# A change to a kernel

A Trainium2 kernel in Tile for eight cores. Each change is traced through the code before it is run; then its result is given, and at the end why.

## The inputs

From the reference program:

~~~python
kernel_name = 'mk_adaln_d1_jaxref_r8_065c93'
~~~

The reference program's inputs, by name, type and shape, before any split over the cores:

~~~text
L0_attn_hidden_states: bfloat16 [4, 1024, 128]
L0_attn_q_a: bfloat16 [16, 128, 64]
L0_attn_q_b: bfloat16 [16, 64, 8]
L0_attn_k_a: bfloat16 [16, 128, 64]
L0_attn_k_b: bfloat16 [16, 64, 8]
L0_attn_v_w: bfloat16 [128, 128]
L0_attn_v_b: bfloat16 [128]
L0_attn_o_w: bfloat16 [128, 128]
L0_attn_o_b: bfloat16 [128]
L0_ffn_gate_w: bfloat16 [128, 8]
L0_ffn_bias: bfloat16 [8]
L0_ffn_up_w: bfloat16 [8, 128, 512]
L0_ffn_up_b: bfloat16 [8, 512]
L0_ffn_down_w: bfloat16 [8, 512, 128]
L0_ffn_down_b: bfloat16 [8, 128]
L0_ffn_sw_up: bfloat16 [128, 512]
L0_ffn_sb_up: bfloat16 [512]
L0_ffn_sw_down: bfloat16 [512, 128]
L0_ffn_sb_down: bfloat16 [128]
L0_c: bfloat16 [4, 128]
L0_wmod: bfloat16 [128, 768]
~~~

## The kernel

This version passes the check below.

~~~python
import numpy as np
import concourse.bass as bass
import concourse.tile as tile
from concourse import mybir
BF = mybir.dt.bfloat16
F32 = mybir.dt.float32
I32 = mybir.dt.int32
AF = mybir.ActivationFunctionType
OP = mybir.AluOpType
AX = mybir.AxisListType
ET = mybir.EngineType
P = 128
NS = 4
H = 16
NE = 8
SCALE = float(1.0 / np.sqrt(8.0))
def input_shard_spec():
    return {
        "L0_attn_hidden_states": (("core_a", "core_b"), None, None),
        "L0_c": (("core_a", "core_b"), None),
    }
def bank_kinds(hf):
    full = []
    if hf == 1:
        for s in range(4):
            for jp in range(2):
                full.append([(s, 2 * jp, 2, 0, 256, 0, False)])
    b = 4 * hf
    own = []
    for jp in range(2):
        own.append([(b, 2 * jp, 2, 0, 256, 0, True)])
    for jp in range(2):
        own.append([(b + 1, 2 * jp, 2, 64, 192, 0, True), (b + 3, 2 * jp, 2, 192, 64, 384, True)])
    own.append([(b + 2, 0, 4, 128, 128, 0, True)])
    kinds = full[:4] + own + full[4:]
    return kinds
def kernel(tc, ins, outs):
    nc = tc.nc
    I = {k[3:]: v for k, v in ins.items()}
    out = outs[0]
    pid = nc.partition_id()
    par = nc.snap(pid % 2, min_val=0, max_val=1)
    mask_np = np.zeros((2, P, 64), np.float32)
    for c in range(2):
        for j in range(64):
            mask_np[c, : 4 * (j // 2) + 2 * c + j % 2 + 1, j] = 1.0
    mask_d = nc.inline_tensor(mask_np, name="maskc")
    with (
        tc.tile_pool(name="const", bufs=1) as cp,
        tc.tile_pool(name="work", bufs=3) as wp,
        tc.tile_pool(name="pt", bufs=8) as ptp,
        tc.tile_pool(name="small", bufs=4) as sp,
        tc.tile_pool(name="ps", bufs=1, space=bass.MemoryType.PSUM) as ps,
    ):
        def bank(b, shape=(P, 512), dt=F32, nb=1):
            return ps.tile(list(shape), dt, name=f"b{b}", offset=2048 * b, bufs=1, tag=f"b{b}_{nb}")
        mcount = [0]
        def tM(shape=(P, 512), dt=F32):
            mcount[0] += 1
            return bank((7, 4)[mcount[0] % 2], shape, dt)
        ms = tc.manual_schedule(engines={ET.PE, ET.DVE, ET.Activation, ET.Pool})
        ms.__enter__()
        ident = cp.tile([P, P], BF, name="ident")
        nc.gpsimd.memset(ident[:], 0.0)
        nc.gpsimd.affine_select(out=ident[:], in_=ident[:], compare_op=OP.not_equal, fill=1.0, base=0, pattern=[[-1, P]], channel_multiplier=1)
        mhalf = cp.tile([P, 4], F32, name="mhalf")
        nc.gpsimd.memset(mhalf[:], -0.5)
        x_sb = cp.tile([P, 2, 4, P], BF, name="x_sb")
        xv = I["attn_hidden_states"][0].rearrange("(f p i) d -> f p i d", f=2, i=4)
        nc.sync.dma_start(out=x_sb[:, 0], in_=xv[0])
        c_col = cp.tile([P, 1], BF, name="c_col")
        nc.scalar.dma_start(out=c_col[:], in_=I["c"].rearrange("o k -> k o"))
        ka = cp.tile([P, 8, P], BF, name="ka")
        nc.sync.dma_start(out=ka[:], in_=I["attn_k_a"].rearrange("h (a i t) r -> (h a) i (t r)", i=8, t=2))
        wmod = cp.tile([P, 768], BF, name="wmod")
        nc.scalar.dma_start(out=wmod[:], in_=I["wmod"][:, :])
        qa = cp.tile([P, 8, P], BF, name="qa")
        nc.sync.dma_start(out=qa[:], in_=I["attn_q_a"].rearrange("h (a i t) r -> (h a) i (t r)", i=8, t=2))
        qb = cp.tile([P, H, 8], BF, name="qb")
        kb = cp.tile([P, H, 8], BF, name="kb")
        for (t_, nm) in ((kb, "attn_k_b"), (qb, "attn_q_b")):
            for h2 in range(2):
                nc.gpsimd.dma_start(out=t_[64 * h2:64 * h2 + 64], in_=I[nm].rearrange("h r e -> r h e"))
        vaug = [cp.tile([P, 4, H, 32], BF, name=f"vaug{f}") for f in range(2)]
        vw = cp.tile([P, P], BF, name="vw")
        nc.sync.dma_start(out=vw[:], in_=I["attn_v_w"][:, :])
        nc.sync.dma_start(out=x_sb[:, 1], in_=xv[1])
        ow = cp.tile([P, P], BF, name="ow")
        nc.sync.dma_start(out=ow[:], in_=I["attn_o_w"][:, :])
        vb_col = cp.tile([P, 1], BF, name="vb_col")
        nc.sync.dma_start(out=vb_col[:], in_=I["attn_v_b"].rearrange("(k o) -> k o", o=1))
        ob_col = cp.tile([P, 1], BF, name="ob_col")
        nc.sync.dma_start(out=ob_col[:], in_=I["attn_o_b"].rearrange("(k o) -> k o", o=1))
        gate_w = cp.tile([P, NE], BF, name="gate_w")
        nc.sync.dma_start(out=gate_w[:], in_=I["ffn_gate_w"][:, :])
        gbias_row = cp.tile([1, NE], BF, name="gbias_row")
        nc.sync.dma_start(out=gbias_row[:], in_=I["ffn_bias"].rearrange("(o e) -> o e", o=1))
        upw = cp.tile([P, NE + 1, 512], BF, name="upw")
        dnw = cp.tile([P, NE + 1, 4, P], BF, name="dnw")
        nc.sync.dma_start(out=upw[:, NE], in_=I["ffn_sw_up"][:, :])
        nc.sync.dma_start(out=dnw[:, NE], in_=I["ffn_sw_down"].rearrange("(p c) d -> p c d", c=4))
        num_np = np.zeros((1, 2, NE, NE), np.float32)
        num_np[0, 0] = np.arange(NE)[None, :]
        num_np[0, 1] = np.arange(NE)[None, :] < np.arange(NE)[:, None]
        num_d = nc.inline_tensor(num_np, name="numc")
        num = cp.tile([1, 2, NE, NE], F32, name="num")
        nc.sync.dma_start(out=num[:], in_=num_d[:, :])
        upb = cp.tile([P, NE + 1, 4], BF, name="upb")
        nc.sync.dma_start(out=upb[:, 0:NE], in_=I["ffn_up_b"].rearrange("e (p c) -> p e c", c=4))
        nc.sync.dma_start(out=upb[:, NE], in_=I["ffn_sb_up"].rearrange("(p c) -> p c", c=4))
        dnb = cp.tile([NE + 1, P], BF, name="dnb")
        nc.sync.dma_start(out=dnb[0:NE], in_=I["ffn_down_b"][:, :])
        nc.sync.dma_start(out=dnb[NE:NE + 1], in_=I["ffn_sb_down"].rearrange("(o d) -> o d", o=1))
        for e in range(0, NE, 2):
            nc.sync.dma_start(out=upw[:, e:e + 2], in_=I["ffn_up_w"][e:e + 2].rearrange("e d i -> d e i"))
            nc.sync.dma_start(out=dnw[:, e:e + 2], in_=I["ffn_down_w"][e:e + 2].rearrange("e (p c) d -> p e c d", c=4))
        ones = cp.tile([P, P], BF, name="ones")
        nc.vector.memset(ones[:], 1.0)
        Wk = cp.tile([P, P], BF, name="Wk")
        Wq = cp.tile([P, 544], BF, name="Wq")
        nc.vector.memset(Wq[:], 0.0)
        def stats(src, n, between=()):
            between = list(between)
            mv = sp.tile([P, n, 2], F32, name="mv")
            sts = []
            for s in range(n):
                st = sp.tile([P, 6], F32, name="st")
                nc.vector.bn_stats(st[:], src[:, s])
                sts.append(st)
            if between:
                between.pop(0)()
            for s in range(n):
                nc.vector.bn_aggr(mv[:, s], sts[s][:])
                if between:
                    between.pop(0)()
            for f_ in between:
                f_()
            r = sp.tile([P, n], F32, name="rstd")
            nc.gpsimd.tensor_scalar(r[:], mv[:, :, 1], 1e-5, None, OP.add)
            nc.gpsimd.tensor_tensor(r[:], r[:], mhalf[:, 0:n], OP.pow)
            return mv, r
        def normalize(src, n, dst, mv, r):
            for s in range(n):
                nc.vector.tensor_scalar(dst[:, s], src[:, s], mv[:, s, 0:1], r[:, s:s + 1], OP.subtract, OP.mult)
        silu = sp.tile([P, 1], F32, name="silu")
        nc.scalar.activation(silu[:], c_col[:], AF.Tanh, scale=0.5)
        silu3 = cp.tile([P, 3], BF, name="silu3")
        def split_silu(k):
            nc.vector.tensor_copy(silu3[:, k:k + 1], silu[:])
        def rest_silu(k):
            nc.vector.tensor_tensor(silu[:], silu[:], silu3[:, k:k + 1], OP.subtract)
        silu_steps = [
            lambda: nc.vector.tensor_scalar(silu[:], silu[:], 0.5, 0.5, OP.mult, OP.add),
            lambda: nc.vector.tensor_tensor(silu[:], silu[:], c_col[:], OP.mult),
            lambda: split_silu(0), lambda: rest_silu(0), lambda: split_silu(1), lambda: rest_silu(1), lambda: split_silu(2),
        ]
        mod = cp.tile([P, 6], F32, name="mod")
        cap1 = cp.tile([P, 2], F32, name="cap1")
        hT = cp.tile([P, 1024], BF, name="hT")
        kT = [cp.tile([P, 512], BF, name=f"kT{f}") for f in range(2)]
        qT = [cp.tile([P, 4, 256], BF, name=f"qT{f}") for f in range(2)]
        vwT = cp.tile([P, P], BF, name="vwT")
        xh = [cp.tile([P, 4, P], BF, name=f"xh{f}") for f in range(2)]
        def to_hT(f, tp, eng):
            for s in range(4):
                for t in range(2):
                    nc.tensor.transpose(tp[64 * t:64 * t + 64, s], xh[f][:, s, t:128:2], ident[:])
            dst = hT[:, 512 * f:512 * f + 512].rearrange("d (p i) -> d i p", i=4)
            n = 4 // len(eng)
            for k, e_ in enumerate(eng):
                d_, t_ = dst[:, n * k:n * k + n], tp[:, n * k:n * k + n]
                if e_ == "act":
                    nc.scalar.activation(d_, t_, AF.Identity, bias=mod[:, 0:1], scale=cap1[:, 0:1])
                else:
                    nc.vector.tensor_scalar(d_, t_, cap1[:, 0:1], mod[:, 0:1], OP.mult, OP.add)
        def copy(eng, dst, src):
            if eng == "act":
                nc.scalar.copy(dst, src)
            else:
                nc.vector.tensor_copy(dst, src)
        def to_kT(f, pt, eng):
            nc.tensor.matmul(pt[:], Wk[:], hT[:, 512 * f:512 * f + 512], start=True, stop=True)
            copy(eng, kT[f][:], pt[:])
        def to_qT(f, jp, pt, eng):
            own = hT[:, 512 * f:512 * f + 512].rearrange("d (p c i) -> d c p i", c=2, i=2)
            for jj in range(2):
                nc.tensor.matmul(pt[:, 256 * jj:256 * jj + 256], Wq[:, 128 * (2 * jp + jj):128 * (2 * jp + jj) + 128], own[:, bass.ds(par, 1)].rearrange("d c p i -> d (c p) i"), start=True, stop=True)
            copy(eng, qT[f][:, 2 * jp:2 * jp + 2].rearrange("p j q -> p (j q)"), pt[:])
        def to_v(f, pt, eng):
            for s in range(4):
                nc.tensor.matmul(pt[:, 128 * s:128 * s + 128], hT[:, 512 * f + 128 * s:512 * f + 128 * s + 128], vwT[:], start=True, stop=True)
            copy(eng, vaug[f][:, :, :, 0:8], pt[:].rearrange("p (s h e) -> p s h e", s=4, h=H))
        def low_rank_T(a_, pt, eng):
            for i in range(8):
                nc.tensor.transpose(pt[:, i], a_[:, i], ident[:])
            aT = wp.tile([P, P, 8], BF, name="aT")
            n = 8 // len(eng)
            for k, e_ in enumerate(eng):
                copy(e_, aT[:, :, n * k:n * k + n].rearrange("r m i -> r i m"), pt[:, n * k:n * k + n])
            return aT
        def combine(aT, b_, pt):
            for h in range(H):
                for t in range(2):
                    nc.tensor.matmul(
                        pt[64 * t:64 * t + 64, 8 * h:8 * h + 8],
                        aT[64 * t:64 * t + 64, 8 * h:8 * h + 8].rearrange("r a i -> r (a i)"),
                        b_[64 * t:64 * t + 64, h], start=True, stop=True)
        mv, r = stats(x_sb[:, 0], 4, silu_steps)
        mask = cp.tile([P, 64], BF, name="mask")
        nc.gpsimd.dma_start(out=mask[:], in_=mask_d[bass.ds(par, 1)].rearrange("o p j -> p (o j)"))
        nc.gpsimd.memset(vaug[0][:], 1.0)
        aTk = low_rank_T(ka, bank(0, (P, 8, P), BF), ["act"])
        mod_ps = bank(5)
        for k in range(6):
            w = wmod[:, 128 * k:128 * k + 128]
            if k < 2:
                for t in range(2):
                    nc.tensor.matmul(mod_ps[64 * t:64 * t + 64, 3 * k:3 * k + 3], w[:, t:128:2], silu3[:], start=True, stop=True)
            else:
                nc.tensor.matmul(mod_ps[:, 3 * k:3 * k + 3], w, silu3[:], start=True, stop=True)
        nc.vector.tensor_reduce(mod[:], mod_ps[:, 0:18].rearrange("p (k t) -> p k t", t=3), AX.X, OP.add)
        nc.vector.tensor_scalar_add(cap1[:], mod[:, 1:5:3], 1.0)
        aTq = low_rank_T(qa, bank(1, (P, 8, P), BF), ["act"])
        normalize(x_sb[:, 0], 4, xh[0], mv, r)
        wk_ps = bank(2)
        combine(aTk, kb, wk_ps)
        nc.vector.tensor_copy(Wk[:], wk_ps[:, 0:P])
        to_hT(0, bank(6, (P, 4, P), BF), ["dve", "act"])
        wq_ps = bank(3)
        combine(aTq, qb, wq_ps)
        nc.vector.tensor_copy(
            Wq[:, 0:544].rearrange("d (j r) -> d j r", r=136)[:, :, 0:P].rearrange("d j (i jj e) -> d j i jj e", i=4, jj=4)[:, :, :, 0],
            wq_ps[:, 0:P].rearrange("d (i j e) -> d j i e", i=4, j=4))
        to_kT(0, bank(7), "act")
        to_qT(0, 0, bank(5), "dve")
        to_qT(0, 1, bank(6), "act")
        tvb = bank(4, (P, P), BF)
        for t in range(2):
            nc.tensor.transpose(tvb[64 * t:64 * t + 64], vw[:, t:128:2], ident[:])
        nc.vector.tensor_copy(vwT[:], tvb[:])
        mv1, r1 = stats(x_sb[:, 1], 4)
        nc.gpsimd.memset(vaug[1][:], 1.0)
        done_q = []
        def prep1():
            to_hT(1, tM((P, 4, P), BF), ["dve"])
            yield 2
            to_qT(1, 0, tM(), "dve")
            yield
            to_qT(1, 1, tM(), "dve")
            done_q.append(1)
            yield
        def prep1b():
            while not done_q:
                yield
            to_kT(1, tM(), "dve")
            yield
            to_v(1, tM(), "dve")
            yield
        gg = cp.tile([P, 2], F32, name="gg")
        owgT = cp.tile([P, P], BF, name="owgT")
        brow = cp.tile([1, 2, P], BF, name="brow")
        gb_bc = cp.tile([P, P], F32, name="gb_bc")
        rank = cp.tile([1, NE], F32, name="rank")
        def late_consts():
            while not done_q:
                yield -1
            sgn = sp.tile([P, 2], F32, name="sgn")
            m2 = mod[:, 2:6:3]
            nc.vector.scalar_tensor_tensor(gg[:], m2, -1.0, m2, OP.mult, OP.max)
            nc.vector.tensor_scalar(sgn[:], m2, 0.0, 2.0, OP.is_ge, OP.mult)
            nc.vector.tensor_scalar_add(sgn[:], sgn[:], -1.0)
            nc.vector.scalar_tensor_tensor(gg[:], gg[:], 0.25, sgn[:], OP.max, OP.mult)
            yield -1
            be = gbias_row[:].unsqueeze(1).to_broadcast([1, NE, NE])
            bo = gbias_row[:].unsqueeze(2).to_broadcast([1, NE, NE])
            above = sp.tile([1, NE, NE], F32, name="above")
            nc.vector.tensor_tensor(above[:], be, bo, OP.is_equal)
            nc.vector.tensor_tensor(above[:], above[:], num[:, 1], OP.mult)
            more = sp.tile([1, NE, NE], F32, name="more")
            nc.vector.tensor_tensor(more[:], be, bo, OP.is_gt)
            nc.vector.tensor_tensor(above[:], above[:], more[:], OP.add)
            nc.vector.tensor_reduce(rank[:], above[:], AX.X, OP.add)
            nc.vector.tensor_scalar(rank[:], rank[:], -1.0, 8.0, OP.mult, OP.add)
            yield -1
            owg = cp.tile([P, P], BF, name="owg")
            nc.vector.tensor_scalar(owg[:], ow[:], gg[:, 0:1], None, OP.mult)
            obg = cp.tile([P, 1], BF, name="obg")
            nc.vector.tensor_tensor(obg[:], ob_col[:], gg[:, 0:1], OP.mult)
            dgb = cp.tile([P, P], BF, name="dgb")
            nc.vector.tensor_scalar(dgb[:], ident[:], gg[:, 1:2], None, OP.mult)
            yield -1
            tp = tM((P, P), BF)
            nc.tensor.transpose(tp[:], owg[:], ident[:])
            nc.vector.tensor_copy(owgT[:], tp[:])
            yield -1
            ps = tM()
            nc.tensor.matmul(ps[0:1, 0:P], vb_col[:], owgT[:], start=True, stop=False)
            nc.tensor.matmul(ps[0:1, 0:P], obg[:], ident[:], start=False, stop=True)
            nc.vector.tensor_copy(brow[:, 0], ps[0:1, 0:P])
            nc.vector.tensor_copy(brow[:, 1], ps[0:1, 0:P])
            yield -1
            ps = tM()
            nc.tensor.matmul(ps[:, 0:P], ones[:], dgb[:], start=True, stop=True)
            nc.vector.tensor_copy(gb_bc[:], ps[:, 0:P])
            yield -1
        Zall = cp.tile([P, 2, 2, H], F32, name="Zall")
        x1 = [cp.tile([P, 2, P], F32, name=f"x1{f}") for f in range(2)]
        h2T = [cp.tile([P, 2, P], BF, name=f"h2T{f}") for f in range(2)]
        wgt = [cp.tile([P, 2, NE], F32, name=f"wgt{f}") for f in range(2)]
        Ytiles = {}
        sel = cp.tile([1, NE], I32, name="sel")
        upb_s = cp.tile([P, NS, 4], BF, name="upb_s")
        wgt_s = [cp.tile([P, 2, NS], F32, name=f"wgt_s{f}") for f in range(2)]
        key = cp.tile([1, NE], F32, name="key")
        srt = cp.tile([1, NE], F32, name="srt")
        ids = []
        pids = []
        def count_used(f):
            used = sp.tile([P, 2, NE], BF, name="used")
            nc.vector.tensor_single_scalar(used[:], wgt[f][:], 0.0, OP.is_gt)
            cnt = tM()
            for t in range(2):
                nc.tensor.matmul(cnt[0:1, 0:NE], ones[:, 0:1], used[:, t], start=(t == 0), stop=(t == 1))
            return cnt
        def route():
            cnt = count_used(0)
            nc.vector.tensor_scalar(key[:], cnt[0:1, 0:NE], 0.5, 16.0, OP.is_ge, OP.mult)
            nc.vector.tensor_tensor(key[:], key[:], rank[:], OP.add)
            nc.vector.max(srt[:], key[:])
            hot = sp.tile([1, NE, NE], F32, name="hot")
            nc.vector.tensor_tensor(hot[:], srt[:].unsqueeze(2).to_broadcast([1, NE, NE]), key[:].unsqueeze(1).to_broadcast([1, NE, NE]), OP.is_equal)
            nc.vector.tensor_tensor(hot[:], hot[:], num[:, 0], OP.mult)
            idf = sp.tile([1, NE], F32, name="idf")
            nc.vector.tensor_reduce(idf[:], hot[:], AX.X, OP.add)
            nc.vector.tensor_copy(sel[:], idf[:])
            yield -2
            for k in range(NS):
                ids.append(nc.values_load(sel[0:1, k:k + 1], engines=(ET.DVE,), min_val=0, max_val=NE - 1))
            for k in range(NS):
                nc.vector.tensor_copy(upb_s[:, k], upb[:, bass.ds(ids[k], 1)].rearrange("p o c -> p (o c)"))
            slot_weights(0)
            yield -1
        accb = [cp.tile([P, 2, P], F32, name=f"accb{f}") for f in range(2)]
        def bias_sum(f):
            wa = sp.tile([P, 2, 16], BF, name="wa")
            nc.vector.tensor_copy(wa[:, :, 0:NE], wgt[f][:])
            nc.vector.memset(wa[:, :, NE:16], 1.0)
            yield -2
            tp = tM((16, 2, P), BF)
            for t in range(2):
                nc.tensor.transpose(tp[:, t], wa[:, t], ident[:])
            waT = sp.tile([16, 2, P], BF, name="waT")
            nc.vector.tensor_copy(waT[:], tp[:])
            yield -1
            ps_ = tM()
            for t in range(2):
                nc.tensor.matmul(ps_[:, 128 * t:128 * t + 128], waT[0:NE + 1, t], dnb[:], start=True, stop=True)
            nc.vector.tensor_copy(accb[f][:], ps_[:, 0:256].rearrange("p (i d) -> p i d", i=2))
            yield
        def slot_weights(f):
            for k in range(NS):
                nc.vector.tensor_copy(wgt_s[f][:, :, k:k + 1], wgt[f][:, :, bass.ds(ids[k], 1)])
        def chain(f):
            yT = wp.tile([P, 4, 256], BF, name="yT")
            for jp in range(2):
                nc.vector.tensor_copy(yT[:, 2 * jp:2 * jp + 2].rearrange("p j q -> p (j q)"), Ytiles[f][jp][:])
            yield 3
            yn = tM((P, 2, 4, P), BF)
            for i2 in range(2):
                for j in range(4):
                    nc.tensor.transpose(yn[:, i2, j], yT[:, j, i2:256:2], ident[:])
                if i2 == 0:
                    yield 1
            ynr = yn[:].rearrange("p t j (i e) -> p t j i e", e=32)
            Z = Zall[:, f].rearrange("p t (i j) -> p t j i", j=4)
            rz = sp.tile([P, 2, 4, 4], F32, name="rz")
            ynat = wp.tile([P, 2, H, 8], BF, name="ynat")
            nc.vector.reciprocal(rz[:].rearrange("p t j i -> p (t j) i"), ynr[:, :, :, :, 8].rearrange("p t j i -> p (t j) i"))
            for t in range(2):
                nc.vector.tensor_tensor(
                    ynat[:, t].rearrange("p (i j) e -> p j i e", j=4), ynr[:, t, :, :, 0:8],
                    rz[:, t].unsqueeze(3).to_broadcast([P, 4, 4, 8]), OP.mult)
            nc.vector.tensor_copy(Zall[:, f, 0].rearrange("p (i j) -> p j i", j=4), ynr[:, 0, :, :, 8])
            nc.vector.tensor_copy(Zall[:, f, 1].rearrange("p (i j) -> p j i", j=4), ynr[:, 1, :, :, 8])
            yield -2
            tp = tM((P, 2, P), BF)
            for t in range(2):
                nc.tensor.transpose(tp[:, t], ynat[:, t].rearrange("p h e -> p (h e)"), ident[:])
            ynT = wp.tile([P, 2, P], BF, name="ynT")
            nc.vector.tensor_copy(ynT[:], tp[:])
            yield 2
            o_ps = tM()
            nc.tensor.matmul(o_ps[:, 0:256], ones[0:1, :], brow[:].rearrange("o i d -> o (i d)"), start=True, stop=False, skip_group_check=True)
            for t in range(2):
                nc.tensor.matmul(o_ps[:, 128 * t:128 * t + 128], ynT[:, t], owgT[:], start=False, stop=(t == 1), skip_group_check=True)
            nc.vector.tensor_tensor(
                x1[f][:], o_ps[:, 0:256].rearrange("p (i d) -> p i d", i=2),
                x_sb[:, f].rearrange("p (c i) d -> p c i d", c=2)[:, bass.ds(par, 1)].rearrange("p c i d -> p (c i) d"), OP.add)
            xh2 = wp.tile([P, 2, P], BF, name="xh2")
            mv, r = stats(x1[f], 2)
            normalize(x1[f], 2, xh2, mv, r)
            yield -4
            tp = tM((P, 2, P), BF)
            for t in range(2):
                nc.tensor.transpose(tp[:, t], xh2[:, t], ident[:])
            nc.vector.tensor_scalar(h2T[f][:], tp[:], cap1[:, 1:2], mod[:, 3:4], OP.mult, OP.add)
            yield -2
            g_ps = tM()
            for t in range(2):
                nc.tensor.matmul(g_ps[:, 8 * t:8 * t + 8], h2T[f][:, t], gate_w[:], start=True, stop=False)
                nc.tensor.matmul(g_ps[:, 8 * t:8 * t + 8], ones[0:1, :], gbias_row[:], start=False, stop=True)
            sc = sp.tile([P, 2, NE], F32, name="sc")
            nc.scalar.activation(sc[:], g_ps[:, 0:16].rearrange("p (i e) -> p i e", i=2), AF.Tanh, scale=0.5)
            nc.vector.tensor_scalar(sc[:], sc[:], 0.5, 0.5, OP.mult, OP.add)
            m8 = sp.tile([P, 2, 8], F32, name="m8")
            for t in range(2):
                nc.vector.max(m8[:, t], sc[:, t])
            den = sp.tile([P, 2], F32, name="den")
            nc.vector.scalar_tensor_tensor(den[:], m8[:, :, 0], 1e-6, m8[:, :, 1], OP.add, OP.add)
            nc.vector.reciprocal(den[:], den[:])
            for t in range(2):
                nc.vector.scalar_tensor_tensor(wgt[f][:, t], sc[:, t], m8[:, t, 1:2], sc[:, t], OP.is_ge, OP.mult)
            nc.vector.tensor_tensor(wgt[f][:], wgt[f][:], den[:].unsqueeze(2).to_broadcast([P, 2, NE]), OP.mult)
            yield -3
            if f == 0:
                yield from route()
                yield from bias_sum(0)
            else:
                slot_weights(1)
                yield
                yield from bias_sum(1)
        banks = [(f, kind, i) for f in range(2) for kind in bank_kinds(f) for i in range(4)]
        groups = []
        pos = 0
        where = {}
        while pos < len(banks):
            n = 2
            for b in range(n):
                where[pos + b] = (len(groups), b)
            groups.append(banks[pos:pos + n])
            pos += n
        pts = {}
        def qk(g):
            grp = groups[g]
            S = bank(2 * (g % 2), (P, 2, 512), nb=2)
            for pc in range(2):
                for b, (f, kind, i) in enumerate(grp):
                    if pc < len(kind):
                        s, j0, nj, q0, n, off, _ = kind[pc]
                        nc.tensor.matmul(
                            S[:, b, off:off + nj * n],
                            kT[s // 4][32 * i:32 * i + 32, 128 * (s % 4):128 * (s % 4) + 128],
                            qT[f][32 * i:32 * i + 32, j0:j0 + nj, q0:q0 + n],
                            start=True, stop=True)
            nb = len(grp)
            PT = ptp.tile([P, 2, 512], BF, name="PT")
            nc.scalar.activation(PT[:, 0:nb], S[:, 0:nb], AF.Exp, scale=SCALE)
            pts[g] = PT
        def masks(g):
            grp = groups[g]
            PT, nb = pts[g], len(groups[g])
            b = 0
            while b < nb:
                geo = [p[2:] for p in grp[b][1]]
                e = b + 1
                while e < nb and [p[2:] for p in grp[e][1]] == geo:
                    e += 1
                for (s, j0, nj, q0, n, off, diag) in grp[b][1]:
                    if diag:
                        v = PT[:, b:e, off:off + nj * n].rearrange("p b (j n) -> p b j n", n=n)[:, :, :, 0:64]
                        nc.vector.tensor_tensor(v, v, mask[:].unsqueeze(1).unsqueeze(1).to_broadcast([P, e - b, nj, 64]), OP.mult)
                b = e
        def pv(q):
            grp = banks[4 * q:4 * q + 4]
            for pc in range(2):
                for jj in range(4):
                    for b, (f, kind, i) in enumerate(grp):
                        if pc < len(kind) and jj < kind[pc][2]:
                            s, j0, nj, q0, n, off, _ = kind[pc]
                            j = j0 + jj
                            if f not in Ytiles:
                                Ytiles[f] = [bank(5), bank(6)]
                            g, b_ = where[4 * q + b]
                            nc.tensor.matmul(
                                Ytiles[f][j // 2][32 * i:32 * i + 32, 256 * (j % 2) + q0:256 * (j % 2) + q0 + n],
                                vaug[s // 4][:, s % 4, 4 * i + j],
                                pts[g][:, b_, off + jj * n:off + jj * n + n],
                                start=(s == 0 and j % 2 == 0), stop=False,
                                skip_group_check=True)
        def step(now, light):
            for item in list(fill):
                if item[1] <= now and (item[3] or not light):
                    try:
                        d = next(item[0]) or 1
                        item[1], item[3] = now + abs(d), d < 0
                        return
                    except StopIteration:
                        fill.remove(item)
        def drain(gen_name):
            for item in list(fill):
                if item[2] == gen_name:
                    for _ in item[0]:
                        pass
                    fill.remove(item)
        n_a = 4 * len(bank_kinds(0))
        lastA = max(g for g, grp in enumerate(groups) if any(b[0] == 0 for b in grp))
        firstB = min(g for g, grp in enumerate(groups) if any(b[0] == 1 for b in grp))
        fill = [[prep1(), 1, "prep1", False], [prep1b(), 1, "prep1b", False], [late_consts(), 1, "late", True]]
        acc = [cp.tile([P, 2, P], F32, name=f"acc{f}") for f in range(2)]
        mine = [cp.tile([P, 2, P], BF, name=f"mine{f}") for f in range(2)]
        every = [cp.tile([P, 8, 256], BF, name=f"every{f}") for f in range(2)]
        ndown = [0]
        nup = [0]
        def expert(f, e):
            h2f = h2T[f][:].rearrange("d i t -> d (i t)")
            hact = wp.tile([P, 4, 256], BF, name="hact")
            k = nup[0]
            nup[0] += 1
            for c2 in range(2):
                U = bank((2 * k + c2) % 4, (P, 2, 256))
                for c1 in range(2):
                    c = 2 * c2 + c1
                    if e is None:
                        w = upw[:, NE, c:512:4]
                    else:
                        w = upw[:, bass.ds(pids[e], 1), c:512:4].rearrange("d o i -> d (o i)")
                    nc.tensor.matmul(U[:, c1], w, h2f, start=True, stop=True)
                for c1 in range(2):
                    c = 2 * c2 + c1
                    b_ = upb[:, NE, c:c + 1] if e is None else upb_s[:, e, c:c + 1]
                    nc.scalar.activation(hact[:, c], U[:, c1], AF.Gelu, bias=b_)
            return hact
        def expert_down(f, e, hact):
            d_ps = bank(5 + ndown[0] % 2)
            ndown[0] += 1
            for c in range(4):
                for t in range(2):
                    w = dnw[:, NE, c] if e is None else dnw[:, bass.ds(pids[e], 1), c].rearrange("p o d -> p (o d)")
                    nc.tensor.matmul(d_ps[:, 128 * t:128 * t + 128], hact[:, c, 128 * t:128 * t + 128], w, start=(c == 0 and t == 0), stop=(c == 3 and t == 1), skip_group_check=True)
            if e is None:
                nc.vector.tensor_tensor(acc[f][:], d_ps[:, 0:256].rearrange("p (i d) -> p i d", i=2), accb[f][:], OP.add)
            else:
                for t in range(2):
                    nc.vector.scalar_tensor_tensor(acc[f][:, t], d_ps[:, 128 * t:128 * t + 128], wgt_s[f][:, t, e:e + 1], acc[f][:, t], OP.mult, OP.add)
        def finish_half(f):
            mx = sp.tile([P, 2], F32, name="mx")
            nc.vector.tensor_reduce(mx[:], acc[f][:], AX.X, OP.max, apply_absolute_value=True)
            nc.vector.tensor_scalar_add(mx[:], mx[:], 1e-5)
            nc.vector.reciprocal(mx[:], mx[:])
            for t in range(2):
                nc.vector.scalar_tensor_tensor(acc[f][:, t], acc[f][:, t], mx[:, t:t + 1], gb_bc[:], OP.mult, OP.mult)
            nc.vector.tensor_tensor(mine[f][:], acc[f][:], x1[f][:], OP.add)
            with tc.collective(replica_groups=[list(range(8))], shared_outs=[every[f][:]], sems=1) as cc:
                (recv,) = cc.sems
                cc.remote_dma_broadcast_einops(every[f][:], mine[f][:].rearrange("p i d -> p (i d)"), remote_sem=recv, repeat="R p f -> S p R f")
                cc.wait_inc(recv, 16, acquire=[every[f][:]])
            nc.sync.dma_start(
                out=out.rearrange("b (f p c i) d -> f p b (c i d)", f=2, c=2, i=2)[f],
                in_=every[f][:].rearrange("p (b c) x -> p b (c x)", c=2))
        G = len(groups)
        for g in range(2):
            qk(g)
        to_v(0, bank(7), "dve")
        masks(0)
        normalize(x_sb[:, 1], 4, xh[1], mv1, r1)
        nq = 0
        nqa = len(bank_kinds(0))
        def pv_upto(g):
            nonlocal nq
            while 4 * nq < len(banks) and where[4 * nq + 3][0] <= g:
                pv(nq)
                nq += 1
                if nq == nqa:
                    fill.insert(0, [chain(0), now[0], "chain", False])
                    step(now[0], False)
        hacts = {}
        def U(f, e):
            hacts[f, e] = expert(f, e)
        def D(f, e):
            expert_down(f, e, hacts.pop((f, e)))
        now = [0]
        own1 = min(g for g, grp in enumerate(groups) if any(b[0] == 1 and b[1][0][0] >= 4 for b in grp))
        for g in range(G):
            now[0] = g
            if g + 2 == firstB:
                drain("prep1")
            if g + 2 == own1:
                drain("prep1b")
            if g + 2 < G:
                qk(g + 2)
            if g + 1 < G:
                masks(g + 1)
            if g == G - 1:
                for nme in ("late", "chain"):
                    drain(nme)
                U(0, None)
            nq0 = nq
            pv_upto(g - 1)
            if g > 0:
                step(g, nq > nq0)
        pv_upto(G - 1)
        for k in range(NS):
            pids.append(nc.values_load(sel[0:1, k:k + 1], engines=(ET.PE,), min_val=0, max_val=NE - 1))
        c1 = chain(1)
        def C(n=1):
            for _ in range(n):
                next(c1)
        C()
        U(0, 0)
        D(0, None)
        C(2)
        U(0, 1)
        C()
        D(0, 0)
        U(0, 2)
        C()
        D(0, 1)
        U(0, 3)
        C()
        U(1, None)
        D(0, 2)
        C()
        U(1, 0)
        D(0, 3)
        C(2)
        U(1, 1)
        C(2)
        D(1, None)
        D(1, 0)
        U(1, 2)
        finish_half(0)
        D(1, 1)
        U(1, 3)
        D(1, 2)
        D(1, 3)
        finish_half(1)
        ms.__exit__(None, None, None)
~~~

## The check

Each version is built for the chip and then run in the instruction-level simulator with its race detector on. The run must end, and the outputs must be finite and agree with the reference within bounds. A version can fail by a data race, a semaphore race, a deadlock, NaN or inf, wrong values, a read of memory that it has not written, or a refusal by the build. The simulator fills memory that was never written with NaN and refuses most reads of bytes that still belong to an earlier tile. Tile gives a tile its slot at its first write; tiles of one tag take their slots in the order in which the code first writes them, while other ready work may be reordered; a deadlock over slots is found when the kernel is built. The race detector takes semaphore waits and drains, with what follows from them, as order. Queue order serves between TensorE's matmuls and transposes, except in the row-tile case below; on another engine it does not order a compute instruction's write after an earlier compute instruction's read, whatever the distance. It also counts as data races, when nothing orders them, two engines on one PSUM bank and 32-partition quadrant, reads included; two matmuls from different row tiles of one tiling mode into one bank and quadrant; and two Pool instructions in which different Q7 cores both read or both write the same 16 partitions, the cores being counted from each operand's start partition. A wait on an engine's compute instruction covers its earlier compute instructions. Most reads of SBUF or PSUM bytes last written under another tensor's name are refused, padding included.

## Change 1, to the kernel above

~~~diff
--- before.py
+++ after.py
@@ -45,6 +45,9 @@
         for j in range(64):
             mask_np[c, : 4 * (j // 2) + 2 * c + j % 2 + 1, j] = 1.0
     mask_d = nc.inline_tensor(mask_np, name="maskc")
+    own_t = 4 * np.arange(P)[None, :, None] + 2 * np.arange(2)[:, None, None] + np.arange(2)[None, None, :]
+    cap_np = np.where(np.arange(512)[None, None, None, :] <= own_t[..., None], 3e38, -3e38).astype(np.float32)
+    cap_d = nc.inline_tensor(cap_np.reshape(2, P, 1024), name="capc")
     with (
         tc.tile_pool(name="const", bufs=1) as cp,
         tc.tile_pool(name="work", bufs=3) as wp,
@@ -383,6 +386,16 @@
             nc.vector.tensor_copy(Zall[:, f, 0].rearrange("p (i j) -> p j i", j=4), ynr[:, 0, :, :, 8])
             nc.vector.tensor_copy(Zall[:, f, 1].rearrange("p (i j) -> p j i", j=4), ynr[:, 1, :, :, 8])
             yield -2
+            yield from after_attention(f, ynat)
+            if f == 0:
+                yield from route()
+                yield from bias_sum(0)
+            else:
+                slot_weights(1)
+                yield
+                yield from bias_sum(1)
+            yield from check(f)
+        def after_attention(f, ynat):
             tp = tM((P, 2, P), BF)
             for t in range(2):
                 nc.tensor.transpose(tp[:, t], ynat[:, t].rearrange("p h e -> p (h e)"), ident[:])
@@ -422,13 +435,86 @@
                 nc.vector.scalar_tensor_tensor(wgt[f][:, t], sc[:, t], m8[:, t, 1:2], sc[:, t], OP.is_ge, OP.mult)
             nc.vector.tensor_tensor(wgt[f][:], wgt[f][:], den[:].unsqueeze(2).to_broadcast([P, 2, NE]), OP.mult)
             yield -3
+        flags = [cp.tile([1, 2], I32, name=f"flags{f}") for f in range(2)]
+        def check(f):
+            za = sp.tile([P, 2, H], F32, name="za")
+            bad = sp.tile([P, 1], F32, name="bad")
+            badb = sp.tile([P, 1], BF, name="badb")
+            nc.vector.tensor_single_scalar(za[:], Zall[:, f], 1e-30, OP.is_ge)
+            nc.vector.scalar_tensor_tensor(za[:], Zall[:, f], 1e30, za[:], OP.is_le, OP.mult)
+            nc.vector.tensor_reduce(bad[:], za[:], AX.XY, OP.add)
+            nc.vector.tensor_single_scalar(badb[:], bad[:], 2 * H - 0.5, OP.is_lt)
+            yield -2
+            cnt = count_used(f) if f == 1 else tM()
+            nc.tensor.matmul(cnt[0:1, 16:17], ones[:, 0:1], badb[:], start=True, stop=True)
+            fl = sp.tile([1, 2], F32, name="fl")
             if f == 0:
-                yield from route()
-                yield from bias_sum(0)
+                nc.vector.tensor_single_scalar(fl[:, 0:1], srt[:, NS:NS + 1], 16.0, OP.is_ge)
             else:
-                slot_weights(1)
-                yield
-                yield from bias_sum(1)
+                late = sp.tile([1, NE], F32, name="latee")
+                nc.vector.tensor_scalar(late[:], key[:], srt[:, NS - 1:NS], None, OP.is_lt)
+                nc.vector.scalar_tensor_tensor(late[:], cnt[0:1, 0:NE], 0.5, late[:], OP.is_ge, OP.mult)
+                nc.vector.tensor_reduce(fl[:, 0:1], late[:], AX.X, OP.max)
+            nc.vector.tensor_single_scalar(fl[:, 1:2], cnt[0:1, 16:17], 0.5, OP.is_ge)
+            nc.vector.tensor_tensor(fl[:, 0:1], fl[:, 0:1], fl[:, 1:2], OP.max)
+            nc.vector.tensor_copy(flags[f][:], fl[:])
+            yield -1
+        def exact_attention(f):
+            cap = cp.tile([P, 2, 512], F32, name="cap", tag="cap")
+            nc.gpsimd.dma_start(out=cap[:].rearrange("p i k -> p (i k)"), in_=cap_d[bass.ds(par, 1)].rearrange("o p k -> p (o k)"))
+            ynat = wp.tile([P, 2, H, 8], BF, name="ynat_s", bufs=1)
+            for h in range(H):
+                i, j = h // 4, h % 4
+                for t in range(2):
+                    sc = wp.tile([P, 2, 512], F32, name="sc_s", bufs=1)
+                    for kh in range(f + 1):
+                        ps_ = bank(kh)
+                        nc.tensor.matmul(ps_[:], qT[f][32 * i:32 * i + 32, j, t:256:2], kT[kh][32 * i:32 * i + 32, :], start=True, stop=True)
+                        if kh == f:
+                            nc.vector.tensor_tensor(sc[:, kh], ps_[:], cap[:, t], OP.min)
+                        else:
+                            nc.vector.tensor_copy(sc[:, kh], ps_[:])
+                    nb = sp.tile([P, 1], F32, name="nb")
+                    nc.vector.tensor_reduce(nb[:], sc[:, 0:f + 1], AX.XY, OP.max)
+                    nc.vector.tensor_scalar(nb[:], nb[:], -SCALE, None, OP.mult)
+                    pe = wp.tile([P, 2, 512], BF, name="pe_s", bufs=1)
+                    nc.scalar.activation(pe[:, 0:f + 1], sc[:, 0:f + 1], AF.Exp, scale=SCALE, bias=nb[:])
+                    zz = sp.tile([P, 1], F32, name="zz")
+                    nc.vector.tensor_reduce(zz[:], pe[:, 0:f + 1], AX.XY, OP.add)
+                    nc.vector.reciprocal(zz[:], zz[:])
+                    y_ps = bank(6)
+                    for kh in range(f + 1):
+                        tp = bank(2 + kh, (P, 4, P), BF)
+                        for b in range(4):
+                            nc.tensor.transpose(tp[:, b], pe[:, kh, 128 * b:128 * b + 128], ident[:])
+                        pT = wp.tile([P, 4, P], BF, name="pT_s", bufs=2)
+                        nc.vector.tensor_copy(pT[:], tp[:])
+                        for b in range(4):
+                            nc.tensor.matmul(y_ps[:, 0:8], pT[:, b], vaug[kh][:, b, h, 0:8], start=(kh == 0 and b == 0), stop=(kh == f and b == 3))
+                    nc.vector.tensor_scalar(ynat[:, t, h], y_ps[:, 0:8], zz[:], None, OP.mult)
+            return ynat
+        def slow_half(f):
+            slow = nc.values_load(flags[f][0:1, 0:1], min_val=0, max_val=1)
+            with tc.If(slow != 0, preferred_fallthrough_block=False):
+                unsafe = nc.values_load(flags[f][0:1, 1:2], min_val=0, max_val=1)
+                with tc.If(unsafe != 0) as cmp:
+                    ynat = exact_attention(f)
+                    for _ in after_attention(f, ynat):
+                        pass
+                    for _ in bias_sum(f):
+                        pass
+                    expert_down(f, None, expert(f, None, name="hact_s"))
+                    for e in range(NE):
+                        expert_down(f, e, expert(f, e, True, name="hact_s"), True)
+                with cmp.Else():
+                    for k in range(NS, NE):
+                        r = nc.values_load(sel[0:1, k:k + 1], engines=(ET.PE, ET.DVE), min_val=0, max_val=NE - 1)
+                        pids.append(r)
+                        ub = sp.tile([P, 4], BF, name="ub")
+                        wb = sp.tile([P, 2], F32, name="wb")
+                        nc.vector.tensor_copy(ub[:], upb[:, bass.ds(r, 1)].rearrange("p o c -> p (o c)"))
+                        nc.vector.tensor_copy(wb[:].unsqueeze(2), wgt[f][:, :, bass.ds(r, 1)])
+                        expert_down(f, len(pids) - 1, expert(f, len(pids) - 1, bias=ub, name="hact_s"), w2=wb)
         banks = [(f, kind, i) for f in range(2) for kind in bank_kinds(f) for i in range(4)]
         groups = []
         pos = 0
@@ -511,37 +597,48 @@
         every = [cp.tile([P, 8, 256], BF, name=f"every{f}") for f in range(2)]
         ndown = [0]
         nup = [0]
-        def expert(f, e):
+        def expert(f, e, static=False, bias=None, name="hact"):
             h2f = h2T[f][:].rearrange("d i t -> d (i t)")
-            hact = wp.tile([P, 4, 256], BF, name="hact")
+            hact = wp.tile([P, 4, 256], BF, name=name)
             k = nup[0]
             nup[0] += 1
             for c2 in range(2):
                 U = bank((2 * k + c2) % 4, (P, 2, 256))
                 for c1 in range(2):
                     c = 2 * c2 + c1
-                    if e is None:
-                        w = upw[:, NE, c:512:4]
+                    if e is None or static:
+                        w = upw[:, NE if e is None else e, c:512:4]
                     else:
                         w = upw[:, bass.ds(pids[e], 1), c:512:4].rearrange("d o i -> d (o i)")
                     nc.tensor.matmul(U[:, c1], w, h2f, start=True, stop=True)
                 for c1 in range(2):
                     c = 2 * c2 + c1
-                    b_ = upb[:, NE, c:c + 1] if e is None else upb_s[:, e, c:c + 1]
+                    if bias is not None:
+                        b_ = bias[:, c:c + 1]
+                    elif e is None or static:
+                        b_ = upb[:, NE if e is None else e, c:c + 1]
+                    else:
+                        b_ = upb_s[:, e, c:c + 1]
                     nc.scalar.activation(hact[:, c], U[:, c1], AF.Gelu, bias=b_)
             return hact
-        def expert_down(f, e, hact):
+        def expert_down(f, e, hact, static=False, w2=None):
             d_ps = bank(5 + ndown[0] % 2)
             ndown[0] += 1
             for c in range(4):
                 for t in range(2):
-                    w = dnw[:, NE, c] if e is None else dnw[:, bass.ds(pids[e], 1), c].rearrange("p o d -> p (o d)")
+                    w = dnw[:, NE if e is None else e, c] if e is None or static else dnw[:, bass.ds(pids[e], 1), c].rearrange("p o d -> p (o d)")
                     nc.tensor.matmul(d_ps[:, 128 * t:128 * t + 128], hact[:, c, 128 * t:128 * t + 128], w, start=(c == 0 and t == 0), stop=(c == 3 and t == 1), skip_group_check=True)
             if e is None:
                 nc.vector.tensor_tensor(acc[f][:], d_ps[:, 0:256].rearrange("p (i d) -> p i d", i=2), accb[f][:], OP.add)
             else:
                 for t in range(2):
-                    nc.vector.scalar_tensor_tensor(acc[f][:, t], d_ps[:, 128 * t:128 * t + 128], wgt_s[f][:, t, e:e + 1], acc[f][:, t], OP.mult, OP.add)
+                    if w2 is not None:
+                        w_ = w2[:, t:t + 1]
+                    elif static:
+                        w_ = wgt[f][:, t, e:e + 1]
+                    else:
+                        w_ = wgt_s[f][:, t, e:e + 1]
+                    nc.vector.scalar_tensor_tensor(acc[f][:, t], d_ps[:, 128 * t:128 * t + 128], w_, acc[f][:, t], OP.mult, OP.add)
         def finish_half(f):
             mx = sp.tile([P, 2], F32, name="mx")
             nc.vector.tensor_reduce(mx[:], acc[f][:], AX.X, OP.max, apply_absolute_value=True)
@@ -628,10 +725,14 @@
         D(1, None)
         D(1, 0)
         U(1, 2)
+        slow_half(0)
         finish_half(0)
         D(1, 1)
         U(1, 3)
         D(1, 2)
         D(1, 3)
+        for _ in c1:
+            pass
+        slow_half(1)
         finish_half(1)
         ms.__exit__(None, None, None)
~~~

### Trace

1. The hunks in order.
 - A: `cap_np`, an inline DRAM tensor `(2, P, 1024)` of ±3e38.
 - B: `chain` hands its tail to `after_attention(f, ynat)`, then runs route/bias or slot_weights/bias, then `check(f)`.
 - C: new `flags`, `check`, `exact_attention` and `slow_half`. New tags are flags0, flags1, za, bad, badb, fl, latee, nb, zz, ub, wb, cap, ynat_s, sc_s, pe_s, pT_s and hact_s. PSUM banks are 0, 1, 2, 3, 5, 6 and the tM pair 7/4.
 - D: `expert` and `expert_down` gain `static`, `bias`, `name` and `w2`.
 - E: the tail calls `slow_half(0)`, exhausts `c1`, and calls `slow_half(1)`.

2. Does the split change what 11 `next(c1)` calls reach? `chain(1)` yields 3, 1, -2, then 2, -4, -2, -3 inside `after_attention`. That makes 7. The bare `yield` is 8, and `bias_sum` yields -2, -1 and a bare one, making 11. The C calls total 1+2+1+1+1+1+2+2 = 11, so the eleventh lands after `accb[1]` is written. `D(1, None)` follows it. `check(1)` is untouched until `for _ in c1: pass`, which precedes `slow_half(1)`, so `flags[1]` is written before it is loaded.

3. For f=0, `drain("chain")` at g = G-1 runs the whole generator, `check(0)` included. `srt` and `key` come from `route()`, which runs earlier in the same generator. `flags[0]` is therefore written long before `slow_half(0)`.

4. `check` operands. `Zall[:, f]` is [P,2,16], filled for t=0 and t=1 by the two copies before `yield -2`. `za` is 0/1, and `AX.XY` sums 32 of them in F32. 32 < 31.5 is false, so `badb` is 0 for sane sums. The matmul takes lhsT [P,1] and rhs [P,1] into `cnt[0:1, 16:17]`. All DVE operands are SBUF, but for at most one PSUM input, which is legal.

5. Does that matmul destroy the counts in `cnt[0:1, 0:8]` when f=1? Its `start=True` clears `has_written` over the bank and quadrant. The Trainium skill's PSUM page states that only bits are cleared and the data stays. The count group closed with t=1 and receives no later accumulation, so the eight values remain readable. DVE reads come after the PE write through the tile dependency.

6. Can the extra tM rotate banks into a deadlock? `cnt` is obtained, written and read within one generator segment, with no yield while it is held. The only tM tile held over a yield is `yn`. Its pause precedes `check` in the same chain, and neither `check` nor `route` keeps a tile across a yield. Bank 7 or 4 frees after the read by DVE, or by ScalarE for `g_ps`, which waits only on earlier work. No cycle forms.

7. Flag values. `key` = 16·used + rank, with rank from 1 to 8. `srt[4] >= 16` says a fifth expert is used. For f=1, `key < srt[3]` marks the experts outside the four slots. `latee` times count ≥ 0.5 gives the missing case, and its max goes to `fl[:, 0:1]`. Both columns of `fl` are written before the copy to I32. The values are 0 or 1, inside `min_val=0, max_val=1`.

8. Does a skipped branch leave something unwritten that is read later? Before `slow_half(0)`, `acc[0]` holds shared plus slots 0 to 3 (`D(0, 3)` is earlier). Before `slow_half(1)`, `D(1, 3)` has completed `acc[1]`. The branch only updates existing `acc`, `x1`, `h2T`, `wgt` and `accb`. Skipping it leaves them valid.

9. Live tiles across the conditional: the hact tiles of (1,1) and (1,2) are pending. The tag has 3 buffers, and the slow path uses `hact_s`, so it takes none of these slots. After it, `D(1, 1)` releases one, and `U(1, 3)` takes the slot already freed by (1,0). The d_ps tiles in banks 5/6 have been read into `acc`, and the U banks of (1,2) release after Gelu. No slot cycle forms.

10. `pids` grows while tracing: 4 entries become 8, then 12. `len(pids) - 1` indexes the entry just appended, and later `D(1, 1..3)` use entries 1 to 3, loaded outside the conditional. No register from inside one branch is used outside it.

11. `exact_attention` banks, h=0: scores go to bank 0 (and 1 for f=1), transposes to 2 and 3, output to 6. At h=3→4 the row tile changes from 0 to 1 on the same bank. Could two row tiles collide? The next write must follow DVE's read of the previous scores, and that read follows the earlier matmul's completion, so they are ordered. At h=15 the pattern is the same. The group on `y_ps` starts at b=0 of kh=0 and stops at b=3 of kh=f.

12. Mask geometry: hT column = token 4p+i, and own queries are 4p+2c+i, matching `own_t`. The cap DMA covers 1024 F32 per partition, both t. −3e38 times SCALE is finite, so Exp gives 0. `qT` holds zero rows outside head j within the 32-row strip, so a 32-row contraction gives one head. `vaug[kh][:, b, h, 0:8]` matches block order.

13. The slow experts: the static variant uses `upb[:, e]` and `wgt[f][:, t, e:e+1]` over all eight after resetting `acc` from the new `accb`. The other variant adds only slots 4 to 7 with `ub` and `wb`. Neither double counts.

14. Space: cap 4 KiB, sc_s 4, pe_s 2, pT_s 2, hact_s 6, ynat_s 0.5, about 19 KiB in all. The large constants are `upw` and `dnw` at 9 KiB each and `vaug` and `every` at 8 KiB each; far from 208 KiB. All PSUM tiles stay at one bank at their offset.

15. GpSimd touches no PSUM in `stats` and the cap load. The cap DMA is F32 to F32. `slow` is loaded on all engines by default, so every engine can take the branch. After `finish_half(0)` each core passes the collective unconditionally, so differing branch choices delay peers without skipping a signal.

16. Weighing: nothing traced fails. The riskiest new access is the register load of `flags[1]`, closed by `for _ in c1: pass`, with the hact slots over the conditional closed by the separate `hact_s` tag. How the builder treats a nested conditional inside the manual schedule is not shown, which leaves some doubt towards a refusal or hang. The forecast is a pass.

Verdict before the run: it passes the check (chance of passing: 78 in 100).

### Result

The version passed the check.

## Why change 1 passed

A near version deadlocked:

~~~text
concourse.bass_interp.DeadlockException: Deadlock detected!
Tile hact_2232 (needed by I-1357, BassTileConditionalBlock from kernel.py::498) is waiting for a slot of tag 'hact' (without tag= or offset=, a tile's tag is its name) of pool 'work' (bufs=3); only 2 of that tag's slots are held (by hact_1291, hact_1332), but this control-flow block can't start until as many are free as its body uses.
If the tiles on a line above must be live at the same time, raise bufs= for their tag or give some of them another tag.
Core 0, ins I-2578, InstTensorReduce from kernel.py::644 deadlocked waiting for instruction I-2427, InstTensorScalarPtr from kernel.py::641 to complete in instruction I-2578
[cut]
~~~

From that version to this one:

~~~diff
--- before.py
+++ after.py
@@ -504,7 +504,7 @@
                     for _ in bias_sum(f):
                         pass
-                    expert_down(f, None, expert(f, None))
+                    expert_down(f, None, expert(f, None, name="hact_s"))
                     for e in range(NE):
-                        expert_down(f, e, expert(f, e, True), True)
+                        expert_down(f, e, expert(f, e, True, name="hact_s"), True)
                 with cmp.Else():
                     for k in range(NS, NE):
@@ -515,5 +515,5 @@
                         nc.vector.tensor_copy(ub[:], upb[:, bass.ds(r, 1)].rearrange("p o c -> p (o c)"))
                         nc.vector.tensor_copy(wb[:].unsqueeze(2), wgt[f][:, :, bass.ds(r, 1)])
-                        expert_down(f, len(pids) - 1, expert(f, len(pids) - 1, bias=ub), w2=wb)
+                        expert_down(f, len(pids) - 1, expert(f, len(pids) - 1, bias=ub, name="hact_s"), w2=wb)
         banks = [(f, kind, i) for f in range(2) for kind in bank_kinds(f) for i in range(4)]
         groups = []
@@ -598,7 +598,7 @@
         ndown = [0]
         nup = [0]
-        def expert(f, e, static=False, bias=None):
+        def expert(f, e, static=False, bias=None, name="hact"):
             h2f = h2T[f][:].rearrange("d i t -> d (i t)")
-            hact = wp.tile([P, 4, 256], BF, name="hact")
+            hact = wp.tile([P, 4, 256], BF, name=name)
             k = nup[0]
             nup[0] += 1
~~~

The weak place is the `hact` slots at `slow_half(0)`. `U(1, 1)` and `U(1, 2)` have filled two of the three `hact` slots by then, and `D(1, 1)` and `D(1, 2)`, which read and so release them, are written after `slow_half(0)`. One slot is free.

The near version's arms took their expert tiles from that same tag. Its message states the deciding rule: the conditional block "can't start until as many are free as its body uses", and two slots are held, by `hact_1291` and `hact_1332` (likely the tiles of (1, 1) and (1, 2); the message does not name them so). `PE` and `DVE` are under `tc.manual_schedule`, so the freeing work stays behind the block, while the block waits for slots only that work frees. The wait between `I-2578` and `I-2427` that the message adds is likely a consequence.

In this version `name="hact_s"` gives the arms a tag of their own, since a tile without `tag=` or `offset=` takes its name as tag. Nothing outside the conditional holds an `hact_s` slot, so the block can start, and `D(1, 1)` follows it. At `slow_half(1)` every `hact` tile has already been read.

Whether the test's data made any core enter an arm is not shown, so the arms' arithmetic counts as not run. The near version gave no program, so nothing reached a chip.

The trace in hindsight. Step 9 decided it: it counted the two pending tiles and closed the slots by "the slow path uses `hact_s`, so it takes none of these slots". It did not state the rule that a whole block waits for as many free slots as its body uses; the message supplies that.

No step that bears on the result is false, but some sentences are too wide. Step 3's `drain("chain")` only finishes a generator that `step` began when `pv_upto` inserted it. Step 6's claim that neither `check` nor `route` keeps a tile across a yield holds for `tM` tiles only, since `check` keeps `badb` across its `yield -2`. Step 14's one bank holds for the PSUM tiles of the change, since `S` in `qk` takes two. The recounts hold: 11 yields against 11 `next(c1)` calls, `pids` 4, 8 and 12 entries long, and 18.5 KiB of listed tiles.

The pass settles step 16's open doubt towards a refusal of a nested conditional inside the manual schedule, which rested on unprinted builder behaviour. It does not settle the arithmetic of the arms in steps 11 to 13, or a hang inside them, if no core entered them. Step 16 ranked the `flags[1]` load first, although the near run shows the slots were the tighter place.

To carry over. When a conditional block is put between the write of a pooled tile and its last read, count the tag's slots still held at the block against all that the block's body uses. Where slots of the tag are held over the block and the body needs more than are free, a larger `bufs=` for that tag or, as here, a tag of its own can serve.
